# A change to a kernel

A Trainium2 kernel in raw Bass for eight cores. Each change is traced through the code before it is run; then its result is given, and at the end why.

## The inputs

From the reference program:

~~~python
kernel_name = 'mk_macaron_d1_jaxref_1024_ffc624'
def setup_inputs(seed: int = 0):
    np.random.seed(seed)
    _w = jnp.asarray
    def _L0_attn_setup():
        import jax, jax.numpy as jnp
        import numpy as np
        DIM = 1024
        H = 16
        D = DIM // H
        CS = 64
        SCALE = D ** (-0.5)
        key = jax.random.key(seed)
        k1, k2, k3 = jax.random.split(key, 3)
        B, N = (4, 4096)
        x = jax.random.normal(k1, (B, N, DIM), dtype=jnp.float32)
        W_qkv = jax.random.normal(k2, (DIM, 3 * DIM), dtype=jnp.float32) * DIM ** (-0.5)
        W_out = jax.random.normal(k3, (DIM, DIM), dtype=jnp.float32) * DIM ** (-0.5)
        return {'x': x, 'W_qkv': W_qkv, 'W_out': W_out}
    _L0_attn_in = _L0_attn_setup()
    def _L0_ffn_setup():
        import jax, jax.numpy as jnp
        import numpy as np
        OUT_FEATURES = 512
        IN_FEATURES = 512
        def _unfold_tt(G1, G2):
            W = jnp.einsum('abcd,cefg->abefdg', G1, G2)
            return W.reshape(OUT_FEATURES, IN_FEATURES)
        key = jax.random.key(seed)
        ks = jax.random.split(key, 5)
        std = np.sqrt(2.0 / IN_FEATURES).astype(np.float32)
        x = jax.random.normal(ks[0], (8, 4096, 2 * IN_FEATURES), dtype=jnp.float32)
        G1_R = jax.random.uniform(ks[1], (1, 32, 4, 32), jnp.float32, -std, std)
        G2_R = jax.random.uniform(ks[2], (4, 16, 1, 16), jnp.float32, -std, std)
        G1_I = jax.random.uniform(ks[3], (1, 32, 4, 32), jnp.float32, -std, std)
        G2_I = jax.random.uniform(ks[4], (4, 16, 1, 16), jnp.float32, -std, std)
        bias_real = jnp.zeros((OUT_FEATURES,), jnp.float32)
        bias_imag = jnp.zeros((OUT_FEATURES,), jnp.float32)
        return {'x': x, 'G1_R': G1_R, 'G2_R': G2_R, 'G1_I': G1_I, 'G2_I': G2_I, 'bias_real': bias_real, 'bias_imag': bias_imag}
    _L0_ffn_in = _L0_ffn_setup()
    _d = {
        "L0_attn_x": _L0_attn_in["x"],
        "L0_attn_W_qkv": _L0_attn_in["W_qkv"],
        "L0_attn_W_out": _L0_attn_in["W_out"],
        "L0_ffn_G1_R": _L0_ffn_in["G1_R"],
        "L0_ffn_G2_R": _L0_ffn_in["G2_R"],
        "L0_ffn_G1_I": _L0_ffn_in["G1_I"],
        "L0_ffn_G2_I": _L0_ffn_in["G2_I"],
        "L0_ffn_bias_real": _L0_ffn_in["bias_real"],
        "L0_ffn_bias_imag": _L0_ffn_in["bias_imag"],
    }
    _x0 = _d["L0_attn_x"]
    _d["L0_attn_x"] = jax.random.normal(jax.random.fold_in(jax.random.key(seed), 1), (8, 2048, 1024), dtype=_x0.dtype)
    del _x0
    return _d
~~~

## The kernel

This version passes the check below. Parts that the changes do not touch are left out, as marked.

~~~python
import numpy as np
import concourse.bass as bass
import concourse.mybir as mybir
from concourse.bass_utils import run_bass_kernel_spmd
from concourse.alu_op_type import AluOpType
from contextlib import ExitStack
F32 = mybir.dt.float32
BF16 = mybir.dt.bfloat16
AF = mybir.ActivationFunctionType
AX = mybir.AxisListType
ADD, SUB, MULT, MAX = AluOpType.add, AluOpType.subtract, AluOpType.mult, AluOpType.max
EQ = AluOpType.is_equal
T = 2048
DM = 1024
NT = 16
NB = 4
EPS = 1e-5
SCALE = 0.125
XSLOTS = 14
RING = 6
NS = 4
GS = SCALE / 64.0
GC = 40.0
FFN_A = [("f1", 4), ("f1", 11), ("f1", 14), ("f2", 8)]
FFN_B = [("f1", 5), ("f2", 0), ("f1", 15), ("f2", 9)]
FFN_C = [("f1", 6), ("f2", 1), ("f2", 4), ("f2", 10)]
FFN_E = [("f1", 7), ("f2", 2), ("f2", 5), ("f2", 11)]
FFN_D = [[("f1", 8), ("f1", 9), ("f1", 10)],
# ... lines 29 to 31 left out
FFN_ORDER = [("f1", t) for t in range(NS)]
for _b in range(NB):
    FFN_ORDER += [FFN_A[_b], FFN_B[_b], FFN_C[_b], FFN_E[_b]] + FFN_D[_b]
RING_AT = {d: k for k, d in enumerate(FFN_ORDER)}
PIECES = []
# ... lines 37 to 50 left out
PIECE_AT = {d: n for n, d in enumerate(PIECES)}
BANK, BEFORE, EMPTIED, ADDED = {}, {}, {}, {}
# ... lines 53 to 79 left out
SIDE = [
# ... lines 81 to 85 left out
EARLY = [[], [("n2", 8), ("n2", 9)], [("n2", 12), ("n2", 13)], []]
MID = [[("n2", 4)], [("n2", 10)], [("n2", 14)], []]
LATE = [[("n2", 5), ("n2", 6), ("n2", 7), ("n1", 8), ("n1", 9), ("n1", 10)],
        [("n2", 11), ("n1", 12), ("n1", 13)],
        [("n2", 15), ("n3", 6), ("n3", 7)],
        [("n3", t) for t in range(12, 16)]]
NORMS = [("n1", 0), ("n1", 1), ("n1", 2), ("n2", 0), ("n1", 3), ("n2", 1), ("n2", 2), ("n2", 3)]
for _b in range(NB):
    for _f in sorted(SIDE[_b]):
        NORMS += SIDE[_b][_f]
    NORMS += EARLY[_b] + MID[_b] + LATE[_b]
STAGED = {d: k for k, d in enumerate(NORMS)}
SIDE_ST = [{0: 4, 1: 5, 2: 6, 3: 7}, {0: 11}, {0: 14, 1: 15}, {}]
OUT_ST = [{0: 8, 1: 9, 2: 10}, {4: 12, 5: 13}, {}, {}]
PRO = [("T", 0), ("F", 0), ("T", 1), ("F", 1), ("T", 2), ("L", 0), ("F", 2), ("T", 3), ("L", 1),
       ("F", 3), ("L", 2), ("L", 3)]
TURNS = [d for d in PRO if d[0] != "F"]
TURN_AT = {d: k for k, d in enumerate(TURNS)}
def by_act(which, t):
    return (which == "n1" and t < NS) or (which == "n3" and t >= 12)
BY_POOL = [d for d in NORMS if not by_act(*d)]
SCALED = {d: k + 1 for k, d in enumerate(BY_POOL)}
def by_pe(which, t):
    return (which == "n1" and t < NS) or (which == "n2" and t < 4)
def tr_count(which, t):
    kinds = [w for w in ("n1", "n2", "n3") if not by_pe(w, t)]
    return 16 * (kinds.index(which) + 1)
C_MASK, C_GM, C_BD, C_IND, C_PRE, C_END = 0, 64, 72, 76, 140, 652
G_A, G_M, G_END = 128, 256, 264
class Steps:
    def __init__(self, sem):
        self.sem = sem
        self.n = 0
    def up(self, instr):
        instr.then_inc(self.sem, 1)
        self.n += 1
def build_program():
    nc = bass.Bass("TRN2", target_bir_lowering=False)
    x_in = nc.dram_tensor("x_in", [T, DM], F32, kind="ExternalInput").ap()
    w_qk = nc.dram_tensor("w_qk", [4, 128, 2, 8, 256], F32, kind="ExternalInput").ap()
    w_v = nc.dram_tensor("w_v", [2, 128, 8, 512], F32, kind="ExternalInput").ap()
    w_out = nc.dram_tensor("w_out", [128, 8, DM], F32, kind="ExternalInput").ap()
    gab_in = nc.dram_tensor("gab_in", [128, G_END], F32, kind="ExternalInput").ap()
    bias_in = nc.dram_tensor("bias_in", [128, DM], F32, kind="ExternalInput").ap()
    cst_in = nc.dram_tensor("cst_in", [128, C_END], F32, kind="ExternalInput").ap()
    y_out = nc.dram_tensor("y_out", [T, DM], F32, kind="ExternalOutput").ap()
    with ExitStack() as st:
        def sb(name, shape, dt):
            return st.enter_context(nc.sbuf_tensor(name, shape, dt))
        def sem(name):
            return st.enter_context(nc.semaphore(name))
# ... lines 137 to 140 left out
        wqk = sb("wqk", [128, 2, 8, DM], BF16)
# ... lines 142 to 144 left out
        ln2t = sb("ln2t", [128, 8, 512], BF16)
        qT = sb("qT", [128, 8, 512], BF16)
        kT = sb("kT", [128, 2, 512], BF16)
        v_sb = sb("v_sb", [128, 4, DM], BF16)
        PT = sb("PT", [128, 8, 4, 128], BF16)
        stage = sb("stage", [128, 3, DM], BF16)
        junk = sb("junk", [128, DM], BF16)
        P = sb("P", [128, 3, 512], BF16)
# ... lines 153 to 155 left out
        msig = sb("msig", [128, 512], BF16)
        bd = sb("bd", [128, 256], BF16)
# ... lines 158 to 171 left out
        rstd = sb("rstd", [128, 48], F32)
# ... lines 173 to 185 left out
        D = st.enter_context(nc.psum_tensor("D", [128, 2048], F32))
        SS = st.enter_context(nc.psum_tensor("SS", [128, 1024], F32))
        PVt = st.enter_context(nc.psum_tensor("PVt", [128, 1024], F32))
        w_ps = [D[:, 0:1024], D[:, 1024:2048], SS[:], PVt[:]]
        def turn_ps(what, t):
            ps = (SS, PVt)[t % 2 if what == "T" else 1 - t % 2]
            return ps[:, 0:512].bitcast(BF16).rearrange("p (f t) -> p f t", t=128)
        def sums_ps(t):
            return (SS, PVt)[t % 2][:, 512:1024].rearrange("p (f t) -> p f t", t=128)
        def expand(eng, e0):
            a = gab[:, G_A + e0 * 16:G_A + e0 * 16 + 64].rearrange("p (e j) -> p e j", j=16)
            m = gab[:, G_M:G_END]
            return eng.tensor_tensor(
                ga[:, e0 * 128:e0 * 128 + 512].rearrange("p (e d j) -> p e d j", d=8, j=16),
                a.unsqueeze(2).broadcast_to((128, 4, 8, 16)),
                m.unsqueeze(1).unsqueeze(3).broadcast_to((128, 4, 8, 16)), MULT)
        def bank(d):
            return D[:, BANK[d] * 512:BANK[d] * 512 + 512]
        s_piece, s_smm, s_csum, s_pre = sem("s_piece"), sem("s_smm"), sem("s_csum"), sem("s_pre")
        s_gate, s_pv, s_wmm, s_tp, s_tm = (sem("s_gate"), sem("s_pv"), sem("s_wmm"), sem("s_tp"),
                                            sem("s_tm"))
        s_ev, s_exp, s_gexp, s_aev = sem("s_ev"), sem("s_exp"), sem("s_gexp"), sem("s_aev")
        s_wr, s_te, s_ts, s_rs = sem("s_wr"), sem("s_te"), sem("s_ts"), sem("s_rs")
        s_seed = sem("s_seed")
        s_n = {"n1": sem("s_n1"), "n2": sem("s_n2"), "n3": sem("s_n3")}
        s_wd, s_le, s_sub, s_rc = sem("s_wd"), sem("s_le"), sem("s_sub"), sem("s_rc")
        s_gx = sem("s_gx")
        s_add = sem("s_add")
        s_st = {"n1": sem("s_st1"), "n2": sem("s_st2"), "n3": sem("s_st3")}
# ... lines 215 to 221 left out
        s_pt = [sem(f"s_pt{f}") for f in range(8)]
        s_xl = [sem(f"s_xl{t}") for t in range(NT)]
        s_y = [sem(f"s_y{t}") for t in range(NT)]
        s_wl = [sem(f"s_wl{i}") for i in range(6)]
        s_wo, s_cst, s_bias, s_g = sem("s_wo"), sem("s_cst"), sem("s_bias"), sem("s_g")
        a_step, d_step, g_step = Steps(sem("a_step")), Steps(sem("d_step")), Steps(sem("g_step"))
        XP_AT = {}
        for w0, t0 in NORMS:
            if w0 != "n2" and not by_pe(w0, t0):
                XP_AT["f1" if w0 == "n1" else "f2", t0] = len(XP_AT) + 1
        def xs(t):
            return x_sb[:, t % XSLOTS, :]
        def w_from(r):
            return w_ps[r].rearrange("p (e m) -> p m e", e=8)
        def w_to(w, eh):
            return w[:].rearrange("p k (b e) -> p (k b) e", e=16)[:, :, eh * 8:eh * 8 + 8]
        def wi_at(eh):
            return wi32[:, eh * 1024:eh * 1024 + 1024].rearrange("p (m e) -> p m e", e=8)
        block = st.enter_context(nc.Block())
        @block.tensor
        def _(te):
            def empty_bank(d):
                if BEFORE[d] is not None:
                    how, n = EMPTIED[BEFORE[d]]
                    if how == "e":
                        te.wait_ge(s_ev, n)
                    else:
                        te.wait_ge(s_add, n)
            def ffn_piece(kind, t, what):
                d = (kind, t, what)
                empty_bank(d)
                lhs = lnf[:, RING_AT[kind, t] % RING]
                w, at = {"r": (ws, 4), "i": (wd, 0), "s": (wr, 8)}[what]
                for i in range(4):
                    mm = te.matmul(bank(d), lhs[:, at + i, :], w[:, i, :], start=i == 0, stop=i == 3)
                mm.then_inc(s_piece, 1)
            def ffn_tile(kind, t):
                wait_turned(kind, t)
                ffn_piece(kind, t, "r")
                ffn_piece(kind, t, "i")
                te.wait_ge(s_xp, XP_AT[kind, t])
                ffn_piece(kind, t, "s")
            def wait_turned(kind, t):
                which = "n1" if kind == "f1" else "n3"
                te.wait_ge(s_tr[t], tr_count(which, t))
            def out_tile(t):
                for h in range(2):
                    empty_bank(("w", t, h))
                for i in range(8):
                    for h in range(2):
                        mm = te.matmul(bank(("w", t, h)), attT[:, i, t % 4 * 128:t % 4 * 128 + 128],
                                       wo[:, i, h * 512:h * 512 + 512], start=i == 0, stop=i == 7)
                        if i == 7:
                            mm.then_inc(s_piece, 1)
            def q_piece(b, f):
                d = ("q", b, f)
                empty_bank(d)
                if b == 0 and f % 2 == 0:
                    te.wait_ge(s_wl[f // 2], 16)
                for i in range(8):
                    mm = te.matmul(bank(d), wqk[:, 0, i, f * 128:f * 128 + 128], ln2t[:, i, :],
                                   start=i == 0, stop=i == 7)
                mm.then_inc(s_piece, 1)
            def k_piece(b, f):
                d = ("k", b, f)
                empty_bank(d)
                for i in range(8):
                    mm = te.matmul(bank(d), wqk[:, 1, i, f * 128:f * 128 + 128], ln2t[:, i, :],
                                   start=i == 0, stop=i == 7)
                mm.then_inc(s_piece, 1)
            def v_piece(b, f):
                d = ("v", b, f)
                empty_bank(d)
                if b == 0 and f % 4 == 0:
                    te.wait_ge(s_wl[4 + f // 4], 16)
                half, i4 = f // 4, f % 4
                for i in range(8):
                    mm = te.matmul(bank(d), ln2t[:, i, i4 * 128:i4 * 128 + 128],
                                   wv[:, i, half * 512:half * 512 + 512], start=i == 0, stop=i == 7)
                mm.then_inc(s_piece, 1)
            def scores(b, f):
                u = 8 * b + f
                te.wait_ge(s_ev, EMPTIED["k", b, f][1])
                so = f % 2 * 512
                if u < 2:
                    te.matmul(SS[:, so:so + 512].rearrange("p (c k) -> p c k", k=64), idn[:],
                              maskneg.unsqueeze(1).broadcast_to((128, 8, 64)),
                              start=True, stop=False, skip_group_check=True)
                else:
                    te.wait_ge(s_seed, u - 1)
                for c in range(8):
                    for hp in range(2):
                        rows = slice(hp * 64, hp * 64 + 64)
                        mm = te.matmul(SS[rows, so + c * 64:so + c * 64 + 64],
                                       qT[rows, f, c * 64:c * 64 + 64],
                                       kT[rows, f % 2, c * 64:c * 64 + 64],
                                       start=False, stop=True, skip_group_check=True)
                mm.then_inc(s_smm, 1)
            def gates(b):
                te.wait_ge(s_glh, 4 * b + 4)
                if b > 0:
                    te.wait_ge(s_aev, 4 * b - 1)
                for f in range(8):
                    g = f // 2
                    mm = te.matmul(PVt[32 * g:32 * g + 32, 512:1024], glh[:, f, :],
                                   qT[:, f, :], start=f % 2 == 0, stop=f % 2 == 1,
                                   skip_group_check=True)
                mm.then_inc(s_gate, 1)
            def chunk_sums(b):
                te.wait_ge(s_ev, EMPTIED["v", b, 7][1])
                for i4 in range(4):
                    t = 4 * b + i4
                    for g in range(4):
                        mm = te.matmul(PVt[32 * g:32 * g + 32, 0:256], ind[:, 30 - 2 * t:62 - 2 * t],
                                       v_sb[:, i4, g * 256:g * 256 + 256],
                                       start=i4 == 0, stop=i4 == 3, skip_group_check=True)
                mm.then_inc(s_csum, 1)
            def prefix_sums(b):
                te.wait_ge(s_chv, b + 1)
                te.matmul(PVt[:, 256:512], pre[:, b * 128:b * 128 + 128], chv[:],
                          start=True, stop=True, skip_group_check=True).then_inc(s_pre, 1)
            def pv(b, j):
                ps = (PVt, SS)[j % 2]
                if j == 0:
                    te.wait_ge(s_ms, b + 1)
                    te.wait_ge(s_bd, b + 1)
                elif j == 1:
                    te.wait_ge(s_exp, 8 * b + 8)
                else:
                    te.wait_ge(s_aev, 4 * b + j - 1)
                te.wait_ge(s_pt[2 * j], 16 * (b + 1))
                te.wait_ge(s_pt[2 * j + 1], 16 * (b + 1))
                tok = msig[32 * j:32 * j + 32, :].rearrange("p (c par q) -> p par c q", par=2, q=64)
                for fp in range(2):
                    for par in range(2):
                        te.matmul(ps[:, par * 512 + fp * 256:par * 512 + fp * 256 + 256],
                                  bd[32 * j:32 * j + 32, fp * 128:fp * 128 + 128],
                                  tok[:, par], start=fp == 0, stop=False, skip_group_check=True)
                for fp in range(2):
                    f = 2 * j + fp
                    for c in range(8):
                        par, i4 = c % 2, c // 2
                        col = par * 512 + fp * 256 + i4 * 64
                        for hp in range(2):
                            d = f * 128 + hp * 64
                            mm = te.matmul(
                                ps[hp * 64:hp * 64 + 64, col:col + 64],
                                v_sb[par * 64:par * 64 + 64, i4, d:d + 64],
                                PT[par * 64:par * 64 + 64, f, i4, hp * 64:hp * 64 + 64],
                                start=False, stop=True, skip_group_check=True)
                mm.then_inc(s_pv, 1)
            te.wait_ge(s_g, 16)
            te.wait_ge(s_gx, 1)
            for e in range(8):
                if e == 4:
                    te.wait_ge(s_gy, 1)
                for r in (2, 3, 0, 1):
                    rows = slice(32 * r, 32 * r + 32)
                    mm = te.matmul(w_ps[r][:, e * 128:e * 128 + 128], ga[rows, e * 128:e * 128 + 128],
                                   gb[rows, :], start=True, stop=True, skip_group_check=True)
            mm.then_inc(s_wmm, 1)
            for what, t in PRO:
                if what == "F":
                    te.wait_ge(s_te, t + 1)
                    if t == 0:
                        te.wait_ge(s_wd, 4)
                        te.wait_ge(s_wr, 4)
                    ffn_piece("f1", t, "r")
                    ffn_piece("f1", t, "i")
                    te.wait_ge(s_ts, t + 1)
                    ffn_piece("f1", t, "s")
                    continue
                te.wait_ge(s_n["n1" if what == "T" else "n2"], t + 1)
                if what == "T" and t < 2:
                    te.wait_ge(s_wr, t + 1)
                    te.wait_ge(s_set, 2)
                elif what == "T":
                    te.wait_ge(s_ts, t - 1)
                    if t == 3:
                        te.wait_ge(s_le, 1)
                else:
                    te.wait_ge(s_ts, t + 2 if t < 3 else 3)
                    if t >= 2:
                        te.wait_ge(s_le, t - 1)
                src = stage[:, STAGED["n1" if what == "T" else "n2", t] % 3, :]
                for i in range(8):
                    mm = te.transpose(turn_ps(what, t)[:, i, :], src[:, i * 128:i * 128 + 128], idn[:])
                mm.then_inc(s_tp, 1)
                if what == "T":
                    for i in range(4):
                        for h in range(2):
                            o = h * 512 + i * 128
                            mm = te.matmul(sums_ps(t)[:, i, :], src[:, o:o + 128], idn[:],
                                           start=h == 0, stop=h == 1, skip_group_check=True)
                    mm.then_inc(s_tm, 1)
            for b in range(NB):
                if b == 0:
                    te.wait_ge(s_le, 4)
                    te.wait_ge(s_cst, 16)
                else:
                    for t in range(4 * b, 4 * b + 4):
                        te.wait_ge(s_tr[t], tr_count("n2", t))
                q_piece(b, 0)
                k_piece(b, 0)
                for f in range(1, 8):
                    q_piece(b, f)
                    scores(b, f - 1)
                    k_piece(b, f)
                    if f >= 2:
                        v_piece(b, f - 2)
                scores(b, 7)
# ... lines 433 to 442 left out
                prefix_sums(b)
                ffn_tile(*FFN_B[b])
                pv(b, 0)
                pv(b, 1)
                ffn_tile(*FFN_C[b])
                pv(b, 2)
                pv(b, 3)
                ffn_tile(*FFN_E[b])
                te.wait_ge(s_aev, 4 * b + 4)
                if b == 0:
                    te.wait_ge(s_wo, 32)
# ... lines 454 to 458 left out
        def _(sc):
            sc.preload_act_table_set("natural_log_exp_and_others")
            def column(which, t):
                m = 16 * (int(which[1]) - 1) + t
                return slice(m, m + 1)
            def squares(which, t):
                m = column(which, t)
                sc.wait_ge(s_st[which], t + 1)
                sc.wait_ge(a_step.sem, a_step.n)
                a_step.up(sc.activation(junk[:], xs(t), AF.Square, bias=negm[:, m],
                                        accum_out=ssq[:, m]))
# ... lines 470 to 481 left out
            def normalise(which, t):
                if not by_act(which, t):
                    scale_of(which, t).then_inc(s_rs, 1)
                    return
                m = column(which, t)
                k = STAGED[which, t]
                a_step.up(scale_of(which, t))
                sc.wait_ge(a_step.sem, a_step.n)
                a_step.up(sc.activation(nmr[:, m], negm[:, m], AF.Identity, scale=rstd[:, m]))
                sc.wait_ge(a_step.sem, a_step.n)
                if k >= 3:
                    w0, t0 = NORMS[k - 3]
                    if by_pe(w0, t0):
                        sc.wait_ge(s_tm if w0 == "n1" else s_tp,
                                   t0 + 1 if w0 == "n1" else TURN_AT["L", t0] + 1)
                    else:
                        sc.wait_ge(s_tr[t0], tr_count(w0, t0))
                sc.activation(stage[:, k % 3, :], xs(t), AF.Identity, bias=nmr[:, m],
                              scale=rstd[:, m]).then_inc(s_n[which], 1)
            def turned(t):
                sc.wait_ge(s_tp, TURN_AT["T", t] + 1)
                sc.copy(lnf[:, t % RING, 0:8], turn_ps("T", t)).then_inc(s_te, 1)
                sc.wait_ge(s_tm, t + 1)
                sc.copy(lnf[:, t % RING, 8:12], sums_ps(t)).then_inc(s_ts, 1)
            sc.wait_ge(s_set, 1)
            sc.wait_ge(s_dset, 1)
            sc.wait_ge(s_wmm, 1)
            for eh in range(2):
                sc.mul(wi_at(eh), w_from(2 + eh), 0.5).then_inc(s_wr, 1)
            sc.mul(w_to(wr, 1), w_from(1), 0.5).then_inc(s_wr, 1)
            normalise("n1", 0)
            sc.wait_ge(s_wd, 2)
            sc.mul(w_to(wr, 0), w_from(0), 0.5).then_inc(s_wr, 1)
            turned(0)
            normalise("n1", 1)
            turned(1)
            normalise("n1", 2)
            normalise("n2", 0)
            turned(2)
            normalise("n1", 3)
            normalise("n2", 1)
            turned(3)
            normalise("n2", 2)
            normalise("n2", 3)
            for b in range(NB):
                def exp_unit(f):
                    u = 8 * b + f
                    sc.wait_ge(s_sub, u + 1)
                    if u >= 3:
                        sc.wait_ge(s_pt[(f - 3) % 8], 16 * (b + (f >= 3)))
                    sc.activation(P[:, u % 3, :], SS[:, f % 2 * 512:f % 2 * 512 + 512], AF.Exp,
                                  scale=SCALE).then_inc(s_exp, 1)
                def seed(f):
                    sc.copy(SS[:, f % 2 * 512:f % 2 * 512 + 512].rearrange("p (c k) -> p c k", k=64),
                            maskneg.unsqueeze(1).broadcast_to((128, 8, 64))).then_inc(s_seed, 1)
                def evict_v(f):
                    d = ("v", b, f)
                    sc.wait_ge(s_piece, PIECE_AT[d] + 1)
                    if b > 0:
                        sc.wait_ge(s_pv, 4 * b)
                    half, i4 = f // 4, f % 4
                    sc.copy(v_sb[:, i4, half * 512:half * 512 + 512], bank(d)).then_inc(s_ev, 1)
                for f in range(8):
                    u = 8 * b + f
                    d = ("q", b, f)
                    sc.wait_ge(s_piece, PIECE_AT[d] + 1)
                    sc.copy(qT[:, f, :], bank(d)).then_inc(s_ev, 1)
                    d = ("k", b, f)
                    sc.wait_ge(s_piece, PIECE_AT[d] + 1)
                    if u >= 2:
                        sc.wait_ge(s_smm, u - 1)
                        sc.wait_ge(s_kred, u - 1)
                    sc.copy(kT[:, f % 2, :], bank(d)).then_inc(s_ev, 1)
                    if f >= 1:
                        exp_unit(f - 1)
# ... lines 557 to 575 left out
                def evict_pv(j):
                    sc.wait_ge(s_pv, 4 * b + j + 1)
                    src = (PVt, SS)[j % 2][:].rearrange("p (par c q) -> p c par q", par=2, q=64)
                    dst = attT[:, 2 * j:2 * j + 2, :].rearrange(
                        "p f (c par q) -> p (f c) par q", par=2, q=64)
                    sc.copy(dst, src).then_inc(s_aev, 1)
# ... lines 582 to 596 left out
        def _(v):
            def stats(which, t):
                m = 16 * (int(which[1]) - 1) + t
                o = bn[:, t % 2, :]
                d_step.up(v.bn_stats(o[:, 0:6], xs(t)[:, 0:512]))
                d_step.up(v.bn_stats(o[:, 6:12], xs(t)[:, 512:1024]))
                v.wait_ge(d_step.sem, d_step.n)
                d_step.up(v.bn_aggr(mv[:, m, :], o))
                v.wait_ge(d_step.sem, d_step.n)
                v.tensor_scalar(negm[:, m:m + 1], mv[:, m, 0:1], -1.0, None,
                                MULT).then_inc(s_st[which], 1)
            def stats_in(t):
                v.wait_ge(s_xl[t], 16)
                stats("n1", t)
            def mean_of(which, t):
                m = 16 * (int(which[1]) - 1) + t
                v.wait_ge(s_add, ADDED["f1" if which == "n2" else "w", t])
                v.tensor_scalar(negm[:, m:m + 1], msum[:, m:m + 1], -1.0 / DM, None,
                                MULT).then_inc(s_st[which], 1)
            def add_parts(kind, t):
                if kind == "f1":
                    v.wait_ge(s_b1, t + 1)
                else:
                    v.wait_ge(s_b3, t + 1)
                r, i = (kind, t, "r"), (kind, t, "i")
                if BANK[r] == 3:
                    v.wait_ge(s_piece, PIECE_AT[r] + 1)
                    v.tensor_tensor(xs(t)[:, 0:512], bank(r), xs(t)[:, 0:512], ADD).then_inc(s_add, 1)
                    v.wait_ge(s_piece, PIECE_AT[i] + 1)
                    v.tensor_tensor(xs(t)[:, 512:1024], bank(i), xs(t)[:, 512:1024],
                                    ADD).then_inc(s_add, 1)
                else:
                    v.wait_ge(s_piece, PIECE_AT[i] + 1)
                    ps = D[:, BANK[r] * 512:BANK[r] * 512 + 1024]
                    v.tensor_tensor(xs(t), ps, xs(t), ADD).then_inc(s_add, 1)
            def add_both(kind, t):
                d = (kind, t, "s")
                v.wait_ge(s_piece, PIECE_AT[d] + 1)
                v.wait_ge(s_add, ADDED[kind, t] - 1)
                x2 = xs(t).rearrange("p (h c) -> p h c", h=2)
                both = bank(d).unsqueeze(1).broadcast_to((128, 2, 512))
                if kind == "f1":
                    v.scalar_tensor_tensor(x2, both, 1.0, x2, MULT, ADD,
                                           accum_out=msum[:, 16 + t:17 + t]).then_inc(s_add, 1)
                    mean_of("n2", t)
                else:
                    v.tensor_tensor(x2, both, x2, ADD).then_inc(s_add, 1)
            def add_out(t):
                v.wait_ge(s_piece, PIECE_AT["w", t, 1] + 1)
                v.wait_ge(s_n["n2"], t + 1)
                b0 = BANK["w", t, 0] * 512
                v.scalar_tensor_tensor(xs(t), D[:, b0:b0 + 1024], 1.0, xs(t), MULT, ADD,
                                       accum_out=msum[:, 32 + t:33 + t]).then_inc(s_add, 1)
                mean_of("n3", t)
            def turned(t):
                v.wait_ge(s_tp, TURN_AT["L", t] + 1)
                v.tensor_copy(ln2t[:, :, t * 128:t * 128 + 128],
                              turn_ps("L", t)).then_inc(s_le, 1)
            d_step.up(v.memset(gcl[:, 0:1], GC / GS))
            v.memset(gcl[:, 1:2], GC).then_inc(s_dset, 1)
# ... lines 657 to 667 left out
            for eh in range(2):
                v.wait_ge(s_wr, (1, 3)[eh])
                v.scalar_tensor_tensor(w_to(ws, eh), w_from(eh), -0.5, wi_at(eh),
                                       MULT, SUB).then_inc(s_wd, 1)
                v.scalar_tensor_tensor(w_to(wd, eh), w_from(eh), -0.5, wi_at(eh),
                                       MULT, ADD).then_inc(s_wd, 1)
            stats_in(2)
            add_parts("f1", 0)
            add_both("f1", 0)
            stats_in(3)
            add_parts("f1", 1)
            add_both("f1", 1)
            turned(0)
            add_parts("f1", 2)
            add_both("f1", 2)
            turned(1)
            add_parts("f1", 3)
            add_both("f1", 3)
            turned(2)
            turned(3)
            for b in range(NB):
                def soft_end(f):
# ... lines 690 to 772 left out
        def _(g):
            def load_qk(i):
                o = i * 256
                g.dma_start(out=wqk[:, :, :, o:o + 256], in_=w_qk[i]).then_inc(s_wl[i], 16)
            def load_v(i):
                o = i * 512
                g.dma_start(out=wv[:, :, o:o + 512], in_=w_v[i]).then_inc(s_wl[4 + i], 16)
            def shift_scale(which, t):
                m = 16 * (int(which[1]) - 1) + t
                k = STAGED[which, t]
                g.wait_ge(s_rs, SCALED[which, t])
                if k >= 3:
                    w0, t0 = NORMS[k - 3]
                    if by_pe(w0, t0):
                        g.wait_ge(s_tm if w0 == "n1" else s_tp,
                                  t0 + 1 if w0 == "n1" else TURN_AT["L", t0] + 1)
                    else:
                        g.wait_ge(s_tr[t0], tr_count(w0, t0))
                g.tensor_scalar(stage[:, k % 3, :], xs(t), negm[:, m:m + 1], rstd[:, m:m + 1],
                                ADD, MULT).then_inc(s_n[which], 1)
            def add_bias(which, t):
                g.wait_ge(s_n[which], t + 1)
                g.tensor_tensor(xs(t), xs(t), bias_sb[:], ADD).then_inc(
                    s_b1 if which == "n1" else s_b3, 1)
            def halves(which, t):
                kind = "f1" if which == "n1" else "f2"
                lhs = lnf[:, RING_AT[kind, t] % RING]
                g.wait_ge(s_tr[t], tr_count(which, t))
                g.tensor_tensor(lhs[:, 8:12], lhs[:, 0:4], lhs[:, 4:8], ADD).then_inc(s_xp, 1)
            def scale_p(b, f):
                u = 8 * b + f
                p3 = P[:, u % 3, :].rearrange("p (c k) -> p c k", k=64)
                g.wait_ge(s_rc, u + 1)
                g.tensor_tensor(p3, p3, smr[:, u % 2].unsqueeze(2).broadcast_to((128, 8, 64)),
                                MULT).then_inc(s_pn, 1)
# ... lines 808 to 811 left out
                            channel_multiplier=-1).then_inc(s_set, 1)
            g.wait_ge(s_g, 16)
            expand(g, 4).then_inc(s_gy, 1)
            g.wait_ge(s_xl[1], 16)
            load_qk(0)
            g.wait_ge(s_bias, 16)
            g.tensor_scalar(bias_sb[:], bias_sb[:], 0.5, 1.0, MULT, MULT).then_inc(s_half, 1)
            g.wait_ge(s_half, 1)
            load_v(0)
            g.dma_start(out=cst[:], in_=cst_in).then_inc(s_cst, 16)
            add_bias("n1", 0)
            load_qk(1)
            add_bias("n1", 1)
            load_qk(2)
            shift_scale("n2", 0)
            add_bias("n1", 2)
            load_v(1)
            shift_scale("n2", 1)
            add_bias("n1", 3)
            load_qk(3)
            shift_scale("n2", 2)
            shift_scale("n2", 3)
            for i in range(2):
                o = i * 512
                g.dma_start(out=wo[:, :, o:o + 512], in_=w_out[:, :, o:o + 512]).then_inc(s_wo, 16)
            for b in range(NB):
                turning = []
                for f in range(8):
                    if f >= 1:
                        scale_p(b, f - 1)
                    for d in turning:
                        halves(*d)
                    turning = SIDE[b].get(f, [])
                    for d in turning:
                        shift_scale(*d)
                        add_bias(*d)
                scale_p(b, 7)
                for d in turning:
                    halves(*d)
                turning = []
                for d in EARLY[b] + MID[b] + LATE[b]:
                    if not by_act(*d):
                        shift_scale(*d)
                    if d[0] != "n2":
                        add_bias(*d)
                    for d0 in turning:
# ... lines 858 to 862 left out
        def _(sync):
            def store(t):
                sync.wait_ge(s_add, ADDED["f2", t])
                sync.dma_start(out=y_out[t * 128:t * 128 + 128, :], in_=xs(t)).then_inc(s_y[t], 16)
            def turn(which, t):
                src = stage[:, STAGED[which, t] % 3, :]
                sync.wait_ge(s_n[which], t + 1)
                if which == "n2":
                    sync.wait_ge(s_piece, PIECE_AT["v", t // 4 - 1, 7] + 1)
                    o = t % 4 * 128
                    sync.dma_start_transpose(ln2t[:, :, o:o + 128], src).then_inc(s_tr[t], 16)
                else:
                    k = RING_AT["f1" if which == "n1" else "f2", t]
                    if k >= RING:
                        kind, t0 = FFN_ORDER[k - RING]
                        sync.wait_ge(s_piece, PIECE_AT[kind, t0, "s"] + 1)
                    sync.dma_start_transpose(lnf[:, k % RING, 0:8], src).then_inc(s_tr[t], 16)
            def turn_p(b, f):
                u = 8 * b + f
                sync.wait_ge(s_pn, u + 1)
                if b > 0:
                    sync.wait_ge(s_pv, 4 * b - 3 + f // 2)
                sync.dma_start_transpose(PT[:, f], P[:, u % 3, :]).then_inc(s_pt[f], 16)
            def load(t):
                sync.dma_start(out=xs(t), in_=x_in[t * 128:t * 128 + 128, :]).then_inc(s_xl[t], 16)
            sync.dma_start(out=gab, in_=gab_in).then_inc(s_g, 16)
            load(0)
            load(1)
            sync.dma_start(out=bias_sb[:], in_=bias_in).then_inc(s_bias, 16)
            for t in range(2, 8):
                load(t)
            for b in range(NB):
# ... lines 895 to 899 left out
                for f in range(8):
                    if f >= 2:
                        turn_p(b, f - 2)
                    if b == 0 and f in (2, 4, 6):
                        load(f + 6)
                        load(f + 7)
                    if f >= 1:
                        for which, t in SIDE[b].get(f - 1, []):
                            turn(which, t)
# ... lines 909 to 912 left out
                if b == 1:
# ... lines 914 to 920 left out
                    for t in (14, 15):
                        sync.wait_ge(s_y[t - XSLOTS], 16)
                        load(t)
                    turn("n1", 12)
# ... lines 925 to 961 left out
def kernel(L0_attn_x, L0_attn_W_qkv, L0_attn_W_out, L0_ffn_G1_R, L0_ffn_G2_R,
           L0_ffn_G1_I, L0_ffn_G2_I, L0_ffn_bias_real, L0_ffn_bias_imag):
    B = L0_attn_x.shape[0]
# ... lines 965 to 996 left out
~~~

## The check

Each version is built for the chip and then run in the instruction-level simulator with its race detector on. The run must end, and the outputs must be finite and agree with the reference within bounds. A version can fail by a data race, a semaphore race, a deadlock, NaN or inf, wrong values, a read of memory that it has not written, or a refusal by the build. The simulator fills memory that was never written with NaN and refuses most reads of bytes that still belong to an earlier tile.

## Change 1, to the kernel above

~~~diff
--- before.py
+++ after.py
@@ -89,7 +89,7 @@
         [("n2", 11), ("n1", 12), ("n1", 13)],
         [("n2", 15), ("n3", 6), ("n3", 7)],
         [("n3", t) for t in range(12, 16)]]
-NORMS = [("n1", 0), ("n1", 1), ("n1", 2), ("n2", 0), ("n1", 3), ("n2", 1), ("n2", 2), ("n2", 3)]
+NORMS = [("n1", t) for t in range(NS)] + [("n2", t) for t in range(NS)]
 for _b in range(NB):
     for _f in sorted(SIDE[_b]):
         NORMS += SIDE[_b][_f]
@@ -97,12 +97,12 @@
 STAGED = {d: k for k, d in enumerate(NORMS)}
 SIDE_ST = [{0: 4, 1: 5, 2: 6, 3: 7}, {0: 11}, {0: 14, 1: 15}, {}]
 OUT_ST = [{0: 8, 1: 9, 2: 10}, {4: 12, 5: 13}, {}, {}]
-PRO = [("T", 0), ("F", 0), ("T", 1), ("F", 1), ("T", 2), ("L", 0), ("F", 2), ("T", 3), ("L", 1),
-       ("F", 3), ("L", 2), ("L", 3)]
-TURNS = [d for d in PRO if d[0] != "F"]
+PRO = [("T", 0), ("T", 1), ("F", 0), ("T", 2), ("F", 1), ("T", 3), ("F", 2), ("L", 0), ("F", 3),
+       ("L", 1), ("Q", 0), ("L", 2), ("L", 3)]
+TURNS = [d for d in PRO if d[0] in "TL"]
 TURN_AT = {d: k for k, d in enumerate(TURNS)}
 def by_act(which, t):
-    return (which == "n1" and t < NS) or (which == "n3" and t >= 12)
+    return (which in ("n1", "n2") and t == 3) or (which == "n3" and t >= 12)
 BY_POOL = [d for d in NORMS if not by_act(*d)]
 SCALED = {d: k + 1 for k, d in enumerate(BY_POOL)}
 def by_pe(which, t):
@@ -188,8 +188,8 @@
         PVt = st.enter_context(nc.psum_tensor("PVt", [128, 1024], F32))
         w_ps = [D[:, 0:1024], D[:, 1024:2048], SS[:], PVt[:]]
         def turn_ps(what, t):
-            ps = (SS, PVt)[t % 2 if what == "T" else 1 - t % 2]
-            return ps[:, 0:512].bitcast(BF16).rearrange("p (f t) -> p f t", t=128)
+            o = 0 if what == "T" or t < 2 else 512
+            return (SS, PVt)[t % 2][:, o:o + 512].bitcast(BF16).rearrange("p (f t) -> p f t", t=128)
         def sums_ps(t):
             return (SS, PVt)[t % 2][:, 512:1024].rearrange("p (f t) -> p f t", t=128)
         def expand(eng, e0):
@@ -321,7 +321,7 @@
                 te.wait_ge(s_glh, 4 * b + 4)
                 if b > 0:
                     te.wait_ge(s_aev, 4 * b - 1)
-                for f in range(8):
+                for f in (0, 2, 4, 6, 1, 3, 5, 7):
                     g = f // 2
                     mm = te.matmul(PVt[32 * g:32 * g + 32, 512:1024], glh[:, f, :],
                                    qT[:, f, :], start=f % 2 == 0, stop=f % 2 == 1,
@@ -341,35 +341,37 @@
                 te.matmul(PVt[:, 256:512], pre[:, b * 128:b * 128 + 128], chv[:],
                           start=True, stop=True, skip_group_check=True).then_inc(s_pre, 1)
             def pv(b, j):
-                ps = (PVt, SS)[j % 2]
                 if j == 0:
                     te.wait_ge(s_ms, b + 1)
                     te.wait_ge(s_bd, b + 1)
-                elif j == 1:
                     te.wait_ge(s_exp, 8 * b + 8)
                 else:
-                    te.wait_ge(s_aev, 4 * b + j - 1)
-                te.wait_ge(s_pt[2 * j], 16 * (b + 1))
-                te.wait_ge(s_pt[2 * j + 1], 16 * (b + 1))
-                tok = msig[32 * j:32 * j + 32, :].rearrange("p (c par q) -> p par c q", par=2, q=64)
+                    te.wait_ge(s_aev, 4 * b + 2)
                 for fp in range(2):
                     for par in range(2):
-                        te.matmul(ps[:, par * 512 + fp * 256:par * 512 + fp * 256 + 256],
-                                  bd[32 * j:32 * j + 32, fp * 128:fp * 128 + 128],
-                                  tok[:, par], start=fp == 0, stop=False, skip_group_check=True)
-                for fp in range(2):
-                    f = 2 * j + fp
-                    for c in range(8):
-                        par, i4 = c % 2, c // 2
-                        col = par * 512 + fp * 256 + i4 * 64
-                        for hp in range(2):
-                            d = f * 128 + hp * 64
-                            mm = te.matmul(
-                                ps[hp * 64:hp * 64 + 64, col:col + 64],
-                                v_sb[par * 64:par * 64 + 64, i4, d:d + 64],
-                                PT[par * 64:par * 64 + 64, f, i4, hp * 64:hp * 64 + 64],
-                                start=False, stop=True, skip_group_check=True)
-                mm.then_inc(s_pv, 1)
+                        for jj in (j, j + 1):
+                            r = slice(32 * jj, 32 * jj + 32)
+                            tok = msig[r].rearrange("p (c par q) -> p par c q", par=2, q=64)
+                            o = par * 512 + fp * 256
+                            te.matmul((PVt, SS)[jj % 2][:, o:o + 256],
+                                      bd[r, fp * 128:fp * 128 + 128], tok[:, par],
+                                      start=fp == 0, stop=False, skip_group_check=True)
+                for jj in (j, j + 1):
+                    te.wait_ge(s_pt[2 * jj], 16 * (b + 1))
+                    te.wait_ge(s_pt[2 * jj + 1], 16 * (b + 1))
+                    for fp in range(2):
+                        f = 2 * jj + fp
+                        for c in range(8):
+                            par, i4 = c % 2, c // 2
+                            col = par * 512 + fp * 256 + i4 * 64
+                            for hp in range(2):
+                                d = f * 128 + hp * 64
+                                mm = te.matmul(
+                                    (PVt, SS)[jj % 2][hp * 64:hp * 64 + 64, col:col + 64],
+                                    v_sb[par * 64:par * 64 + 64, i4, d:d + 64],
+                                    PT[par * 64:par * 64 + 64, f, i4, hp * 64:hp * 64 + 64],
+                                    start=False, stop=True, skip_group_check=True)
+                    mm.then_inc(s_pv, 1)
             te.wait_ge(s_g, 16)
             te.wait_ge(s_gx, 1)
             for e in range(8):
@@ -380,7 +382,24 @@
                     mm = te.matmul(w_ps[r][:, e * 128:e * 128 + 128], ga[rows, e * 128:e * 128 + 128],
                                    gb[rows, :], start=True, stop=True, skip_group_check=True)
             mm.then_inc(s_wmm, 1)
+            def qk_half(which, f, h):
+                d = (which, 0, f)
+                if h == 0:
+                    empty_bank(d)
+                    te.wait_ge(s_wl[0], 16)
+                c = slice(h * 256, h * 256 + 256)
+                for i in range(8):
+                    mm = te.matmul(bank(d)[:, c], wqk[:, "qk".index(which), i, f * 128:f * 128 + 128],
+                                   ln2t[:, i, c], start=i == 0, stop=i == 7, skip_group_check=True)
+                if h == 1:
+                    mm.then_inc(s_piece, 1)
             for what, t in PRO:
+                if what == "Q":
+                    te.wait_ge(s_le, 2)
+                    for f in range(2):
+                        qk_half("q", f, 0)
+                        qk_half("k", f, 0)
+                    continue
                 if what == "F":
                     te.wait_ge(s_te, t + 1)
                     if t == 0:
@@ -397,12 +416,8 @@
                     te.wait_ge(s_set, 2)
                 elif what == "T":
                     te.wait_ge(s_ts, t - 1)
-                    if t == 3:
-                        te.wait_ge(s_le, 1)
                 else:
-                    te.wait_ge(s_ts, t + 2 if t < 3 else 3)
-                    if t >= 2:
-                        te.wait_ge(s_le, t - 1)
+                    te.wait_ge(s_ts, 3 + t % 2)
                 src = stage[:, STAGED["n1" if what == "T" else "n2", t] % 3, :]
                 for i in range(8):
                     mm = te.transpose(turn_ps(what, t)[:, i, :], src[:, i * 128:i * 128 + 128], idn[:])
@@ -421,12 +436,20 @@
                 else:
                     for t in range(4 * b, 4 * b + 4):
                         te.wait_ge(s_tr[t], tr_count("n2", t))
-                q_piece(b, 0)
-                k_piece(b, 0)
+                if b == 0:
+                    qk_half("q", 0, 1)
+                    qk_half("k", 0, 1)
+                    qk_half("q", 1, 1)
+                    scores(0, 0)
+                    qk_half("k", 1, 1)
+                else:
+                    q_piece(b, 0)
+                    k_piece(b, 0)
                 for f in range(1, 8):
-                    q_piece(b, f)
-                    scores(b, f - 1)
-                    k_piece(b, f)
+                    if b > 0 or f > 1:
+                        q_piece(b, f)
+                        scores(b, f - 1)
+                        k_piece(b, f)
                     if f >= 2:
                         v_piece(b, f - 2)
                 scores(b, 7)
@@ -443,10 +466,8 @@
                 prefix_sums(b)
                 ffn_tile(*FFN_B[b])
                 pv(b, 0)
-                pv(b, 1)
                 ffn_tile(*FFN_C[b])
                 pv(b, 2)
-                pv(b, 3)
                 ffn_tile(*FFN_E[b])
                 te.wait_ge(s_aev, 4 * b + 4)
                 if b == 0:
@@ -506,21 +527,21 @@
             sc.wait_ge(s_set, 1)
             sc.wait_ge(s_dset, 1)
             sc.wait_ge(s_wmm, 1)
-            for eh in range(2):
-                sc.mul(wi_at(eh), w_from(2 + eh), 0.5).then_inc(s_wr, 1)
+            sc.mul(wi_at(0), w_from(2), 0.5).then_inc(s_wr, 1)
+            normalise("n1", 0)
+            sc.mul(wi_at(1), w_from(3), 0.5).then_inc(s_wr, 1)
             sc.mul(w_to(wr, 1), w_from(1), 0.5).then_inc(s_wr, 1)
-            normalise("n1", 0)
+            normalise("n1", 1)
             sc.wait_ge(s_wd, 2)
             sc.mul(w_to(wr, 0), w_from(0), 0.5).then_inc(s_wr, 1)
             turned(0)
-            normalise("n1", 1)
             turned(1)
             normalise("n1", 2)
+            normalise("n1", 3)
+            turned(2)
             normalise("n2", 0)
-            turned(2)
-            normalise("n1", 3)
+            turned(3)
             normalise("n2", 1)
-            turned(3)
             normalise("n2", 2)
             normalise("n2", 3)
             for b in range(NB):
@@ -672,17 +693,17 @@
                 v.scalar_tensor_tensor(w_to(wd, eh), w_from(eh), -0.5, wi_at(eh),
                                        MULT, ADD).then_inc(s_wd, 1)
             stats_in(2)
+            stats_in(3)
             add_parts("f1", 0)
             add_both("f1", 0)
-            stats_in(3)
             add_parts("f1", 1)
             add_both("f1", 1)
-            turned(0)
             add_parts("f1", 2)
             add_both("f1", 2)
-            turned(1)
+            turned(0)
             add_parts("f1", 3)
             add_both("f1", 3)
+            turned(1)
             turned(2)
             turned(3)
             for b in range(NB):
@@ -812,46 +833,50 @@
                             channel_multiplier=-1).then_inc(s_set, 1)
             g.wait_ge(s_g, 16)
             expand(g, 4).then_inc(s_gy, 1)
-            g.wait_ge(s_xl[1], 16)
-            load_qk(0)
+            shift_scale("n1", 0)
             g.wait_ge(s_bias, 16)
             g.tensor_scalar(bias_sb[:], bias_sb[:], 0.5, 1.0, MULT, MULT).then_inc(s_half, 1)
+            shift_scale("n1", 1)
+            load_qk(0)
             g.wait_ge(s_half, 1)
+            add_bias("n1", 0)
             load_v(0)
+            shift_scale("n1", 2)
+            add_bias("n1", 1)
+            add_bias("n1", 2)
+            load_qk(1)
+            shift_scale("n2", 0)
+            add_bias("n1", 3)
+            shift_scale("n2", 1)
+            load_qk(2)
+            shift_scale("n2", 2)
             g.dma_start(out=cst[:], in_=cst_in).then_inc(s_cst, 16)
-            add_bias("n1", 0)
-            load_qk(1)
-            add_bias("n1", 1)
-            load_qk(2)
-            shift_scale("n2", 0)
-            add_bias("n1", 2)
             load_v(1)
-            shift_scale("n2", 1)
-            add_bias("n1", 3)
             load_qk(3)
-            shift_scale("n2", 2)
-            shift_scale("n2", 3)
             for i in range(2):
                 o = i * 512
                 g.dma_start(out=wo[:, :, o:o + 512], in_=w_out[:, :, o:o + 512]).then_inc(s_wo, 16)
+            for t in range(8, XSLOTS):
+                g.dma_start(out=xs(t), in_=x_in[t * 128:t * 128 + 128, :]).then_inc(s_xl[t], 16)
             for b in range(NB):
-                turning = []
                 for f in range(8):
                     if f >= 1:
                         scale_p(b, f - 1)
-                    for d in turning:
+                    for d in SIDE[b].get(f - 2, []):
                         halves(*d)
-                    turning = SIDE[b].get(f, [])
-                    for d in turning:
+                    for d in SIDE[b].get(f, []):
                         shift_scale(*d)
                         add_bias(*d)
                 scale_p(b, 7)
-                for d in turning:
-                    halves(*d)
                 turning = []
                 for d in EARLY[b] + MID[b] + LATE[b]:
-                    if not by_act(*d):
-                        shift_scale(*d)
+                    if b == 3:
+                        for d0 in turning:
+                            halves(*d0)
+                        add_bias(*d)
+                        turning = [d]
+                        continue
+                    shift_scale(*d)
                     if d[0] != "n2":
                         add_bias(*d)
                     for d0 in turning:
@@ -900,9 +925,6 @@
                 for f in range(8):
                     if f >= 2:
                         turn_p(b, f - 2)
-                    if b == 0 and f in (2, 4, 6):
-                        load(f + 6)
-                        load(f + 7)
                     if f >= 1:
                         for which, t in SIDE[b].get(f - 1, []):
                             turn(which, t)
~~~

### Trace

1. The diff, hunk by hunk.
 - `NORMS` becomes n1 0..3, then n2 0..3, so `STAGED` is n1 t -> t and n2 t -> 4+t (stage slots 0,1,2,0,1,2,0,1).
 - `PRO` is reordered and gains `("Q", 0)`. `TURNS` keeps T and L.
 - `by_act` covers n1 3, n2 3 and n3 12..15, which changes `BY_POOL`, `SCALED` and who raises `s_n`.
 - `turn_ps` places L 0, L 1 at offset 0 and L 2, L 3 at offset 512 of SS/PVt.
 - `gates` changes loop order. `pv` handles two j per call and changes its waits.
 - `qk_half` is new: banks of q/k 0,1, `s_wl[0]`, `s_piece`. The T and L waits change.
 - The block-0 opening of the tensor queue uses the second halves.
 - The Scalar prologue, Vector prologue and Pool prologue are reordered. Pool now scales n1 0..2 and loads x 8..13. `halves` moves one trip later. Sync loses the loads of 8..13.

2. `turn_ps` and its waits. T 0 uses SS after `s_wr`>=1 (`wi_at(0)` from `w_from(2)`=SS), and T 1 uses PVt after `s_wr`>=2 (`w_from(3)`). The new Scalar order raises these in the same order: wi 0, wi 1, wr 1, wr 0. T 2 waits `s_ts`>=1 and T 3 waits `s_ts`>=2, so the earlier tenant is copied out. L t waits `s_ts, 3 + t % 2`: L 0 and L 2 need T 2 drained from SS, and L 1 and L 3 need T 3 drained from PVt. L 2 sits in a different bank from L 0. Scores follow `te.wait_ge(s_le, 4)`. These close.

3. `qk_half`. First halves run after `s_le`>=2, which covers ln2t columns 0:256. Second halves run after `s_le`>=4. `load_qk(0)` brings columns 0:256, enough for f=0,1, behind `s_wl[0]`. The second half's start flag clears the bank's bits, but the Trainium skill's PSUM page says data is kept, and the first half is finished by then. `s_piece` rises q0, k0, q1, k1, as in the old code. The `BANK` lines are left out; each half asks `empty_bank` first.

4. `pv`. For j=0, `s_ms`, `s_bd` and `s_exp`>=8b+8 free PVt and SS; for j=2, `s_aev`>=4b+2 covers both evictions. In the seed loop jj=j goes to PVt and jj=j+1 to SS, so one bank sees one row strip there. `PT` waits precede each jj. `gates` starts four groups in four separate quadrants, then adds to each. Both close.

5. Do the prologue queues block each other? Pool: shift n1 0 needs `s_rs`>=1, and n1 1 needs 2. Scalar reaches both before `sc.wait_ge(s_wd, 2)`. T 0 and T 1 follow, then turned 0 and 1, then scale n1 2 (`s_rs` 3). Pool's n1 2 follows `load_v(0)`. n2 0 (`s_rs` 4) needs Scalar past `turned(2)`, hence T 2, hence Pool's earlier n1 2. `add_bias("n1", 3)` on Pool needs Scalar's n1 3, which comes before `turned(2)`. Vector's `turned(0)` sits after f1 2, and PE issues L 0 after F 2. No cycle appears.

6. Who raises `s_n["n1"]`? Formerly all of n1 0..3 came from Scalar. Now `shift_scale` on Pool ends with `.then_inc(s_n[which], 1)` for t=0,1,2, and Scalar's `normalise("n1", 3)` ends with the same increment. PE's T 2 waits `te.wait_ge(s_n[...], t + 1)`, that is 3. Question: can Scalar's increment for tile 3 arrive before Pool's for tile 2?
 - Scalar's order is `turned(1)`, `normalise("n1", 2)`, `normalise("n1", 3)`. `turned(1)` proves T 1 ran, hence Pool's 0 and 1 are counted: the value is 2.
 - `normalise("n1", 2)` takes the branch `scale_of(which, t).then_inc(s_rs, 1); return` and waits for nothing from Pool's answer.
 - `normalise("n1", 3)` has k=3 with `NORMS[0]` = n1 0, so it waits only `s_tm`>=1, already met by T 0. The statistics for tile 3 come from `stats_in(3)`, which Vector now runs before `add_parts("f1", 0)` and which needs only `s_xl[3]`.
 - Pool's n1 2 needs `s_rs`>=3 and stands behind `load_qk(0)`, `add_bias("n1", 0)` and `load_v(0)`. `scale_of` is left out; no printed line makes it wait on Pool's tile 2.
 
 So the value 3 can be {Pool 0, Pool 1, Scalar 3} or {Pool 0, 1, 2}.

7. Consequence on the first case: T 2 passes its wait and transposes `stage[:, 2]`, which Pool has not written, or is still writing. `s_ts`>=1 does not close it, because that concerns T 0. Pool's own `add_bias("n1", 2)` waits on the same value 3. The overview page of the Trainium skill says engines are parallel and meet only through semaphores, so queue order on Scalar says nothing about Pool.

8. The same question for `s_n["n2"]`: Pool raises 0, 1, 2 and Scalar raises 3. Scalar's n2 3 has k=7, so it waits on `NORMS[4]` = n2 0, `s_tp` after L 0. That proves Pool's n2 0 only. Its mean needs f1 3 added, and Vector places `turned(0)` before that, again only L 0. Pool's n2 2 waits `s_rs`>=6, which Scalar raises just before its n2 3. Hence L 2's wait for 3 can also be met by tile 3, with no printed line preventing it.

9. Remaining places. Pool loads 8..13 into fresh x slots with their own semaphores. `halves` at f-2 would drop any keys 6 and 7 of `SIDE`; those lines are partly left out, so nothing is concluded. In block 3, all of n3 12..15 go to Scalar, and the loop skips `shift_scale`. Slot reuse on stage for k=3..7 is guarded by `s_tm` or `s_tp`.

10. Weighing. No certain hang or wrong bank use was found. The splitting of one counter between Pool and Scalar leaves waits for 3 on `s_n["n1"]` and `s_n["n2"]` that different increments can meet, and the data access behind them is unordered as a result. The n1 case is met first, at T 2. The forecast is a semaphore race; the remaining doubt is the unseen `scale_of`.

Verdict before the run: it fails with a semaphore race (chance of passing: 17 in 100).

### Result

The version failed with a semaphore race.

~~~text
SemaphoreRace: Pool (I-5062) waits for semaphore $118 s_n1 >= 3, which can be met by Pool (I-5059) (incremented it to 3) and also by Activation (I-3304) (incremented it to 4): on hardware the wait may pass after either.
~~~

## Trying a fix

Step 6 found this fault. The message's waiter, I-5062, is the Pool wait in `add_bias("n1", 2)` that step 7 names; I-5059 is Pool's tile 2 increment and I-3304 Scalar's for tile 3. Scalar must follow Pool's count; step 8's `s_n["n2"]` needs the same.

~~~diff
--- before.py
+++ after.py
@@ -518,4 +518,6 @@
                     else:
                         sc.wait_ge(s_tr[t0], tr_count(w0, t0))
+                if which != "n3":
+                    sc.wait_ge(s_n[which], t)
                 sc.activation(stage[:, k % 3, :], xs(t), AF.Identity, bias=nmr[:, m],
                               scale=rstd[:, m]).then_inc(s_n[which], 1)
~~~

Scalar's increment to 4 now follows Pool's first three on both counters, so every wait for 3 counts Pool only. No cycle appears: Pool's n1 2 needs `s_rs`>=3, and n2 2 needs `s_rs`>=6, `s_tm`>=4 and the earlier n1 3, all available before Scalar's new waits. A second fault may remain in `qk_half`, the unseen bank order or the shifted `halves`, where any `SIDE` keys 6 and 7 would be dropped. Chance of passing: 77 in 100.

The patched version passed the check.

The run confirms the new Scalar waits for 3 on `s_n["n1"]` and `s_n["n2"]`; no second fault showed in the simulator, and the patched version was not run on a chip. The patch cures the race but gives up an overlap: Scalar's whole activation for tile 3, not just its increment, follows Pool's tile 2. Neither counter's wait was tested alone. `s_n["n3"]` still has two producers, as in the first kernel.

## Why change 1 failed

A wait for at least a count names no producer. An increment it does not count is safe when ordered after the wait or after the increments counted; Activation's was ordered after neither.

Before the change, Scalar raised the counts of n1 0..3 in its own order, and Pool raised all of n2.

A chip would be exposed too. The overview page of the Trainium skill says engines run in parallel and meet only through semaphores, so `T 2` could transpose `stage[:, 2]` before Pool wrote it (not run).

The trace in hindsight. Step 6 decided it, and steps 7 and 8 hold as well. Step 8's n2 case is not in the message; the patched version orders it with the same wait.

Step 3 errs in its last sentence: `qk_half` calls `empty_bank(d)` only under `if h == 0`, so the second half does not ask again; the first half's wait still covers the bank. Step 5 errs where it concludes from `T 2` that Pool's n1 2 has run: before the patch Scalar's increment for tile 3 could meet `T 2`'s wait for 3, as step 6 shows. Pool's n2 0 still follows its own n1 2 in Pool's queue, so the finding of no cycle stands.

Step 6 rested partly on `scale_of`, which is left out; the result settles that doubt. The patch leaves `qk_half`, `pv`, `halves` and the order of the prologue calls as they were, so its pass also settles the doubts on them, for the simulator only.

To carry over. When a change moves some increments of a counting semaphore to another engine, check for every wait on it whether the other engine's increment can stand in for the awaited one. For a wait for at least a count, each increment that it does not count and that can stand in for a counted one must be ordered after that wait or after the increments that it counts.
